# A change to a kernel

A Trainium2 kernel in raw Bass. Each change is traced through the code before it is run; then its result is given, and at the end why.

## The inputs

From the reference program:

~~~python
kernel_name = 'mk_decoder_preln_d1_seqx_r4_526f86'
~~~

The reference program's inputs, by name, type and shape:

~~~text
x: float32 [4, 512, 512]
ctx_2048: float32 [4, 512, 512]
L0_attn_Wq: float32 [512, 512]
L0_attn_Wk: float32 [128, 512]
L0_attn_Wv: float32 [128, 512]
L0_attn_Wo: float32 [512, 512]
L0_ffn_w_gate: float32 [2048, 512]
L0_ffn_w_up: float32 [2048, 512]
L0_ffn_w_down: float32 [512, 2048]
~~~

## The kernel

This version passes the check below. Parts that the changes do not touch are left out, as marked.

~~~python
import numpy as np
import concourse.bass as bass
from concourse import mybir
from contextlib import ExitStack
F32 = mybir.dt.float32
F32R = mybir.dt.float32r
BF16 = mybir.dt.bfloat16
ALU = mybir.AluOpType
ACT = mybir.ActivationFunctionType
AX = mybir.AxisListType
P = 128
BATCH, SEQ, DIM = 4, 512, 512
TOKENS = BATCH * SEQ
TILES = TOKENS // P
TPB = SEQ // P
KD = DIM // P
HEADS, GROUPS, HDIM = 32, 8, 16
GSZ = HEADS // GROUPS
XHEADS, XROWS = 8, 64
FF = 2048
KF = FF // P
LN_EPS = 1e-5
Q_EPS = 1e-5
MAGIC = 12582912.0
NEG = -1e30
LOWEST = -3e38
STACK = 96
UNROLL = 4
XSLOTS = 6
def rounds(eng, n, body, peel=1, drain=1):
    for q in range(n + drain):
        for u in range(UNROLL):
            body(q, u)
def lagged(q, u, lag):
    r, s = (u - lag) // UNROLL, (u - lag) % UNROLL
    return q + r, s, UNROLL * (q + r) + s
def live(i, n):
    return not isinstance(i, int) or 0 <= i < n
def due(value):
    return not isinstance(value, int) or value > 0
class Store:
    def __init__(self, nc, ctx, phase, sems_ctx):
        self.nc, self.ctx, self.phase, self.sems_ctx = nc, ctx, phase, sems_ctx
    def sb(self, name, shape, dt=F32):
        return self.ctx.enter_context(self.nc.sbuf_tensor(f"{self.phase}_{name}", shape, dt))
    def ps(self, name, shape, dt=F32):
        return self.ctx.enter_context(self.nc.psum_tensor(f"{self.phase}_{name}", shape, dt))
    def sem(self, name):
        return self.sems_ctx.enter_context(self.nc.semaphore(f"{self.phase}_{name}"))
    def sems(self, name, n=UNROLL):
        return [self.sem(f"{name}{k}") for k in range(n)]
def project_qkv(nc, io, scr, keep):
    with ExitStack() as ctx:
        m = Store(nc, ctx, "a", keep["semaphores"])
        NQ = DIM // P
        NT = NQ + 1
        W = DIM + 2 * P
# ... lines 58 to 63 left out
        parts = m.sb("parts", [P, NT, 3, SEQ], BF16)
        rest = m.sb("rest", [P, 2, SEQ])
        wst = m.sb("wst", [P, 3, FF]); absjunk = m.sb("absjunk", [P, 2, FF], BF16)
# ... lines 67 to 70 left out
        pv = m.ps("pv", [P, TPB, P])
        wraw_in, wof_in = m.sem("wraw_in"), m.sem("wof_in")
        consts, ident_z = m.sem("consts"), m.sem("ident_z")
        ones_set = m.sem("ones_set")
# ... lines 75 to 81 left out
        wst_in = m.sems("wst_in", 3)
        abs_done, total, scaled = m.sem("abs_done"), m.sem("total"), m.sem("scaled")
        block = ctx.enter_context(nc.Block())
# ... lines 85 to 87 left out
        def _(sp):
# ... lines 89 to 98 left out
            def body(b, more):
                for t in range(NT):
                    sp.wait_ge(part_l, NT * b + t + 1)
                    sp.wait_ge(part_m, NT * b + t + 1)
                    sp.wait_ge(part_h, NT * b + t + 1)
                    if t < NQ:
                        dst = scr["qp"][:, bass.ds(DIM * b + P * t, P), :]
                    else:
                        dst = scr["kp"][:, bass.ds(P * b, P), :]
                    sp.dma_start(dst.rearrange("s r c -> r s c"), parts[:, t, :, :]).then_inc(parts_out[t], 16)
                    if more and t in (1, 2, 3):
                        load_ffn(b + 1, t - 1)
# ... lines 111 to 121 left out
        def _(pool):
# ... lines 123 to 128 left out
            for name in ("ident", "identb"):
                nc.gpsimd.affine_select(out=keep[name][:], in_=keep[name][:], compare_op=ALU.not_equal, fill=1.0,
                                        base=0, pattern=[[-1, P]], channel_multiplier=1)
            nc.gpsimd.affine_select(out=keep["mask_qk"][:, SEQ - P:], in_=keep["mask_qk"][:, SEQ - P:],
                                    compare_op=ALU.is_ge, fill=NEG, base=0, pattern=[[-1, P]], channel_multiplier=1)
            nc.gpsimd.affine_select(out=keep["mask_kq"][:], in_=keep["mask_kq"][:], compare_op=ALU.is_ge, fill=NEG,
                                    base=0, pattern=[[0, GSZ], [1, P]], channel_multiplier=-1).then_inc(consts, 1)
# ... lines 136 to 143 left out
            def body(b):
                for t in range(NT):
                    g = NT * b + t
                    pool.wait_ge(rest_done, g + 1)
                    if due(16 * b):
                        pool.wait_ge(parts_out[t], 16 * b)
                    if due(g):
                        pool.wait_ge(part_l, g)
                    pool.sem_inc(keep["pool_passed"], 1)
                    nc.gpsimd.tensor_scalar(parts[:, t, 1, :], rest[:, (NT * b + t) % 2, :], 1.0, 0.0, ALU.mult,
                                            ALU.add).then_inc(part_m, 1)
                    pool.wait_ge(part_m, g + 1)
                    nc.gpsimd.tensor_tensor(parts[:, t, 2, :], rest[:, (NT * b + t) % 2, :], parts[:, t, 1, :],
                                            ALU.subtract).then_inc(part_l, 1)
# ... lines 158 to 217 left out
        def _(dve):
# ... lines 219 to 221 left out
            def norm(b):
# ... lines 223 to 225 left out
                for t in range(TPB):
                    dve.wait_ge(stat_done, TPB * b + t + 1)
                    dve.sem_inc(keep["dve_passed"], 1)
# ... lines 229 to 232 left out
                for t in range(TPB):
                    nc.vector.tensor_scalar(xn[:, t, :], x[:, t, :], mv[:, t, 0:1], rstd[:, t:t + 1], ALU.subtract,
                                            ALU.mult).then_inc(normed, 1)
            def split(b, k):
                dve.wait_ge(hi_done, KD * b + k + 1)
                nc.vector.tensor_tensor(xlo[:, b % 2, k, :], tr[k % 2][:], xhi[:, b % 2, k, :].bitcast(F32),
                                        ALU.subtract).then_inc(lo_done, 1)
            def remainder(b, t):
# ... lines 241 to 244 left out
                nc.vector.tensor_tensor(rest[:, g % 2, :], pj[t][:], parts[:, t, 0, :], ALU.subtract).then_inc(rest_done, 1)
# ... lines 246 to 249 left out
            nc.vector.tensor_tensor(wlo[:], wraw[:], whi[:].bitcast(F32), ALU.subtract).then_inc(w_split, 1)
            split(0, 2)
            split(0, 3)
            for b in range(BATCH):
                more = b + 1 < BATCH
                if more:
                    norm(b + 1)
                else:
                    dve.wait_ge(wof_in, 16)
                    nc.vector.tensor_scalar(keep["wo_hi"][:], wof[:], 1.0, None, ALU.mult).then_inc(w_split, 1)
                    dve.wait_ge(w_split, 2)
                    nc.vector.tensor_tensor(keep["wo_lo"][:], wof[:], keep["wo_hi"][:].bitcast(F32), ALU.subtract)
# ... lines 262 to 272 left out
            nc.vector.reduce_sum(tsum[:], pv[:, 0, 0:3 * BATCH].rearrange("p (w b) -> p w b", w=3), AX.X).then_inc(scaled, 1)
            dve.wait_ge(scaled, 1)
            nc.vector.tensor_scalar(keep["wscale"][:], tsum[:], 1.0 / (FF * DIM), Q_EPS, ALU.mult, ALU.add).then_inc(scaled, 1)
            dve.wait_ge(scaled, 2)
            nc.vector.reciprocal(keep["winv"][:], keep["wscale"][:])
        @block.tensor
        def _(pe):
            pe.wait_ge(consts, 1)
            pe.wait_ge(ones_set, 1)
            def turn(b, k):
                if due(KD * b + k - 1):
                    pe.wait_ge(lo_done, KD * b + k - 1)
                for t in range(TPB):
                    last = nc.tensor.transpose(tr[k % 2][:, t * P:(t + 1) * P], xn[:, t, k * P:(k + 1) * P],
                                               keep["ident"][:])
                last.then_inc(transposed, 1)
            def turn_v(b):
                pe.wait_ge(v_read, b + 1)
                for t in range(TPB):
                    last = nc.tensor.transpose(pv[:, t, :], vts[:, t * P:(t + 1) * P], keep["ident"][:])
                last.then_inc(v_turned, 1)
            def tile(b, t):
                if t == NT:
                    if b > 0:
                        pe.wait_ge(v_kept, b)
                elif b > 0:
                    pe.wait_ge(rest_done, NT * (b - 1) + t + 1)
                bank = pj[t][:] if t < NT else pv[:].rearrange("p t c -> p (t c)")
                n = 0
                for k in range(KD):
                    for wp, xp in ((whi, xhi), (whi, xlo), (wlo, xhi)):
                        last = nc.tensor.matmul(bank, wp[:, k, t * P:(t + 1) * P], xp[:, b % 2, k, :], start=n == 0,
                                                stop=n == 3 * KD - 1)
                        n += 1
                last.then_inc(projected if t < NT else v_projected, 1)
            pe.wait_ge(normed, TPB)
            for k in range(KD):
                turn(0, k)
            pe.wait_ge(w_split, 1)
            for b in range(BATCH):
                more = b + 1 < BATCH
                pe.wait_ge(lo_done, KD * (b + 1))
                tile(b, 0)
                if b > 0:
                    turn_v(b - 1)
                tile(b, 1)
                tile(b, 2)
                if more:
                    pe.wait_ge(normed, TPB * (b + 2))
                    turn(b + 1, 0)
                    turn(b + 1, 1)
                tile(b, 3)
                if more:
                    turn(b + 1, 2)
                    turn(b + 1, 3)
                tile(b, 4)
                tile(b, 5)
            turn_v(BATCH - 1)
            pe.wait_ge(abs_done, 3 * BATCH)
            pe.wait_ge(v_kept, BATCH)
            nc.tensor.matmul(pv[:, 0, 0:3 * BATCH], ones[:], asum[:].rearrange("p w b -> p (w b)"), start=True,
# ... lines 334 to 340 stand in the diff
        ks = m.sb("ks", [P, UNROLL, SEQ], BF16)
        width = [SEQ - kb * P for kb in range(TPB)]
# ... lines 343 to 594 stand in the diff
                     io["ctx"][bass.ds(XROWS * head, XROWS), :]).then_inc(keep["k_in"][slot], 16)
def load_query_rows(sp, scr, keep, slot, head):
    for half in range(2):
        sp.dma_start(keep["qh"][half * XROWS:(half + 1) * XROWS, slot, :].bitcast(F32),
                     scr["xh"][bass.ds(XROWS * head, XROWS), :]).then_inc(keep["q_in"][slot], 16)
    sp.dma_start(keep["ql"][0:XROWS, slot, :].bitcast(F32), scr["xl"][bass.ds(XROWS * head, XROWS), :]).then_inc(keep["q_in"][slot], 16)
def output_projection(nc, io, scr, keep):
    with ExitStack() as ctx:
        m = Store(nc, ctx, "c", keep["semaphores"])
        o = m.sb("o", [P, UNROLL, DIM]); x = m.sb("x", [P, UNROLL, DIM])
        hi = m.sb("hi", [P, 2, KD, P], F32R); lo = m.sb("lo", [P, 2, KD, P], F32R)
        x1 = m.sb("x1", [P, UNROLL, DIM]); xn = m.sb("xn", [P, 2, DIM])
        xh = m.sb("xh", [P, UNROLL, DIM], F32R); xl = m.sb("xl", [P, UNROLL, DIM], F32R)
        stats = m.sb("stats", [P, 2, 6]); mv = m.sb("mv", [P, 2, 2]); rstd = m.sb("rstd", [P, 2])
        veps = m.sb("veps", [P, 2]); veps_done = m.sem("veps_done")
        tr = [m.ps(f"tr{k}", [P, KD, P]) for k in range(2)]; pj = [m.ps(f"pj{k}", [P, DIM]) for k in range(2)]
        ox_in, stored = m.sems("ox_in"), m.sems("stored")
        turned, hi_done, lo_done, projected = (m.sem(s) for s in ("turned", "hi_done", "lo_done", "projected"))
        x1_done, stat_done, aggr_done, rstd_done, normed = (m.sem(s) for s in ("x1_done", "stat", "aggr", "rstd", "normed"))
        xh_done, xl_done = m.sem("xh_done"), m.sem("xl_done")
        block = ctx.enter_context(nc.Block())
        @block.sync
        def _(sp):
            def body(q, u):
                i = UNROLL * q + u
                if live(i, TILES):
                    if due(i - UNROLL + 1):
                        sp.wait_ge(turned, i - UNROLL + 1)
                    sp.dma_start(o[:, u, :], scr["o"][bass.ds(P * i, P), :]).then_inc(ox_in[u], 16)
                    if due(i - UNROLL + 1):
                        sp.wait_ge(x1_done, i - UNROLL + 1)
                    sp.dma_start(x[:, u, :], io["x"][bass.ds(P * i, P), :]).then_inc(ox_in[u], 16)
            rounds(sp, TILES // UNROLL, body, drain=0)
            for i in range(2):
                load_context_rows(sp, io, keep, i, i)
            for s in range(UNROLL * XROWS // P):
                sp.wait_ge(stored[s], 48)
            for i in range(UNROLL):
                load_query_rows(sp, scr, keep, i, i)
        @block.gpsimd
        def _(pool):
            def body(q, u):
                _, s, j = lagged(q, u, 1)
                if live(j, TILES):
                    s = s % 2
                    pool.wait_ge(aggr_done, j + 1)
                    pool.sem_inc(keep["pool_passed"], 1)
                    nc.gpsimd.tensor_scalar(veps[:, s:s + 1], mv[:, s, 1:2], LN_EPS, None, ALU.add).then_inc(veps_done, 1)
                    pool.wait_ge(veps_done, j + 1)
                    nc.gpsimd.tensor_tensor(rstd[:, s:s + 1], veps[:, s:s + 1], keep["minus_half"][:, 0:1],
                                            ALU.pow).then_inc(rstd_done, 1)
            rounds(pool, TILES // UNROLL, body)
        @block.scalar
        def _(act):
            def body(q, u):
                i = UNROLL * q + u
                if live(i, TILES):
                    act.wait_ge(turned, i + 1)
                    if due(i - 1):
                        act.wait_ge(projected, i - 1)
                    nc.scalar.activation(hi[:, u % 2, :, :], tr[u % 2][:], ACT.Copy).then_inc(hi_done, 1)
                r, s, j = lagged(q, u, 2)
                if live(j, TILES):
                    act.wait_ge(normed, j + 1)
                    if due(48 * r):
                        act.wait_ge(stored[s], 48 * r)
                    nc.scalar.activation(xh[:, s, :], xn[:, s % 2, :], ACT.Copy).then_inc(xh_done, 1)
                r, s, j = lagged(q, u, 3)
                if live(j, TILES):
                    act.wait_ge(xl_done, j + 1)
                    for name, tile in (("x1", x1), ("xh", xh), ("xl", xl)):
                        act.dma_start(scr[name][bass.ds(P * j, P), :], tile[:, s, :].bitcast(F32)).then_inc(stored[s], 16)
            rounds(act, TILES // UNROLL, body, peel=2)
# ... lines 668 to 670 left out
        def _(dve):
            def body(q, u):
                i = UNROLL * q + u
                if live(i, TILES):
                    dve.wait_ge(hi_done, i + 1)
                    nc.vector.tensor_tensor(lo[:, u % 2, :, :], tr[u % 2][:], hi[:, u % 2, :, :].bitcast(F32),
                                            ALU.subtract).then_inc(lo_done, 1)
                r, s, j = lagged(q, u, 1)
                if live(j, TILES):
# ... lines 680 to 683 left out
                    nc.vector.tensor_tensor(x1[:, s, :], pj[s % 2][:], x[:, s, :], ALU.add).then_inc(x1_done, 1)
# ... lines 685 to 687 left out
                    dve.sem_inc(keep["dve_passed"], 1)
                    nc.vector.bn_aggr(mv[:, s % 2, :], stats[:, s % 2, :]).then_inc(aggr_done, 1)
                _, s, j = lagged(q, u, 2)
                if live(j, TILES):
                    dve.wait_ge(xh_done, j + 1)
                    nc.vector.tensor_tensor(xl[:, s, :], xn[:, s % 2, :], xh[:, s, :].bitcast(F32),
                                            ALU.subtract).then_inc(xl_done, 1)
                r, s, j = lagged(q, u, 1)
                if live(j, TILES):
                    dve.wait_ge(rstd_done, j + 1)
                    nc.vector.tensor_scalar(xn[:, s % 2, :], x1[:, s, :], mv[:, s % 2, 0:1], rstd[:, s % 2:s % 2 + 1],
                                            ALU.subtract, ALU.mult).then_inc(normed, 1)
            rounds(dve, TILES // UNROLL, body, peel=2)
        @block.tensor
        def _(pe):
            def body(q, u):
                i = UNROLL * q + u
                if live(i, TILES):
# ... lines 706 to 708 left out
                    for k in range(KD):
                        last = nc.tensor.transpose(tr[u % 2][:, k, :], o[:, u, k * P:(k + 1) * P], keep["ident"][:])
                    last.then_inc(turned, 1)
                r, s, j = lagged(q, u, 1)
                if live(j, TILES):
# ... lines 714 to 717 left out
                    for k in range(KD):
                        for xp, wp in ((hi, "wo_hi"), (hi, "wo_lo"), (lo, "wo_hi")):
                            last = nc.tensor.matmul(pj[s % 2][:], xp[:, s % 2, k, :], keep[wp][:, k, :], start=n == 0,
# ... lines 721 to 724 left out
def cross_attention(nc, io, scr, keep):
    STEPS = BATCH * XHEADS
    PAIRS = STEPS // 2
    H = XROWS
    SCALE = float(XROWS) ** -0.5
    BANKS = 3
    with ExitStack() as ctx:
# ... lines 732 to 738 left out
        mx = m.sb("mx", [P, 2, KD]); mrow = m.sb("mrow", [KD, UNROLL, P], F32R)
        rden = m.sb("rden", [P, 2, DIM]); y = m.sb("y", [P, 2, DIM]); x1 = m.sb("x1", [P, 2, DIM]); x2 = m.sb("x2", [P, 2, DIM])
        p1 = [m.ps(f"p1{k}", [P, DIM]) for k in range(BANKS)]
        p2 = [m.ps(f"p2{k}", [P, DIM]) for k in range(BANKS)]
        pn = m.ps("pn", [P, DIM]); pd = m.ps("pd", [P, DIM])
        k_in, q_in, vt_in, m_in = keep["k_in"], keep["q_in"], m.sems("vt_in", 2), m.sems("m_in")
# ... lines 745 to 747 left out
        p1_full, p1_used = m.sem("p1_full"), m.sem("p1_used")
        scores, exps, halved, totalled, summed, weighted = (m.sem(s) for s in ("scores", "exps", "halved", "totalled", "summed", "weighted"))
        rden_done, y_done, x2_done = m.sem("rden_done"), m.sem("y_done"), m.sem("x2_done")
        block = ctx.enter_context(nc.Block())
# ... lines 752 to 758 left out
        TURNED = 1
        def p1_before(i, k):
            if isinstance(i, int):
                return max(5 * i + k - 1, 0) if i < STEPS else 5 * STEPS - 1
            return 5 * i + k - 1
        def p1_bank(u, k):
            return p1[(5 * u + k) % BANKS]
        def p1_through_turned(i):
            return 5 * STEPS if isinstance(i, int) and i == STEPS - 1 else p1_before(i + 1, TURNED) + 1
        def use_of(block_index):
            return block_index if block_index == 0 else block_index + 1
        @block.sync
        def _(sp):
            def body(q, u):
# ... lines 773 to 812 left out
        def _(pool):
# ... lines 814 to 817 left out
            def body(q, u):
                _, s4, i4 = lagged(q, u, 4)
# ... lines 820 to 838 left out
        def _(act):
            def body(q, u):
                i = UNROLL * q + u
                _, s3, i3 = lagged(q, u, 3)
# ... lines 843 to 862 left out
        def _(dve):
            def body(q, u):
                _, s1, i1 = lagged(q, u, 1)
                r2, s2, i2 = lagged(q, u, 2)
                def maximum(n):
                    if live(i1, STEPS):
                        dve.wait_ge(p1_full, p1_before(i1, use_of(n)) + 1)
                        nc.vector.reduce_max(mx[:, s1 % 2, n:n + 1], p1_bank(u, use_of(n))[:], AX.X).then_inc(p1_used, 1)
# ... lines 871 to 911 left out
        def _(pe):
            def body(q, u):
                r1, s1, i1 = lagged(q, u, 1)
                _, s2, i2 = lagged(q, u, 2)
                r3, s3, i3 = lagged(q, u, 3)
                def first_scores(n):
                    if not live(i1, STEPS):
                        return
                    if n == 0:
                        pe.wait_ge(q_in[s1], 48 * (r1 + 1))
                        pe.wait_ge(kl_done, i1 + 1)
                    k = use_of(n)
                    near = 5 * u + k < 2 or isinstance(i1, int) and i1 == 0
                    before = p1_before(i1, k) - (1 if near else 2)
                    if due(before):
                        pe.wait_ge(p1_used, before)
                    nc.tensor.matmul(p1_bank(u, k)[:], qh[:, s1, n * P:(n + 1) * P], kk[:, s1, :], start=True,
                                     stop=True).then_inc(p1_full, 1)
                def second_scores(n):
# ... lines 931 to 941 left out
                    bank, blk = p2[g % BANKS], slice(n * P, (n + 1) * P)
                    nc.tensor.matmul(bank[:], kk[:, s3, blk], qh[:, s3, :], start=True, stop=False)
                    nc.tensor.matmul(bank[:], kh[:, s3, blk], ql[:, s3, :], start=False, stop=True).then_inc(scores, 1)
                def turn_maxima():
                    if live(i2, STEPS):
                        pe.wait_ge(p1_used, 5 * i2 + 4)
                        nc.tensor.transpose(p1_bank(u, TURNED)[0:KD, 0:P], mx[:, s2 % 2, :], keep["ident"][:]).then_inc(p1_full, 1)
                pr = first_pair(q, u) if u % 2 else last_pair(q, u)
                slots = (0, 1) if u in (1, 2) else (2, 3)
                def sum_probs():
# ... lines 952 to 956 left out
                    for a in slots:
                        last = nc.tensor.matmul(pd[a % 2 * H:(a % 2 + 1) * H, :], keep["ones64"][:], total[:, a, :], start=True, stop=True)
                    last.then_inc(summed, 1)
                def weigh(nb):
                    if not live(pr, PAIRS):
                        return
                    if nb == 0:
                        if due(pr):
                            pe.wait_ge(y_done, pr)
                        pe.wait_ge(vt_in[slots[0] // 2], 32 * (q if u == 2 else q - 1))
                    for a in slots:
                        last = nc.tensor.matmul(pn[a % 2 * H:(a % 2 + 1) * H, :], vt[:, a, nb, :], probs[:, a, nb, :],
                                                start=nb == 0, stop=nb == KD - 1, skip_group_check=True)
                    if nb == KD - 1:
                        last.then_inc(weighted, 1)
# ... lines 972 to 983 left out
    BANKS = 3
# ... lines 985 to 1002 left out
        S = {n: m.sem(n + "_ok") for n in names}
        block = ctx.enter_context(nc.Block())
        LAST = TILES + 4
# ... lines 1006 to 1147 left out
                    dve.sem_inc(keep["dve_passed"], 1)
# ... lines 1149 to 1195 left out
                        last = nc.tensor.matmul(pd[j % 2][:], ht[:, j % 2, k, :], keep["wd"][:, k, :], start=k == 0, stop=k == KF - 1)
                    last.then_inc(S["down"], 1)
def decoder(nc, io, out):
    scr = {
        "qp": nc.dram_tensor("q_parts", (3, TOKENS, SEQ), BF16).ap(),
        "kp": nc.dram_tensor("k_parts", (3, BATCH * P, SEQ), BF16).ap(),
        "o": nc.dram_tensor("attn_out", (TOKENS, DIM), F32).ap(),
        "x1": nc.dram_tensor("x1", (TOKENS, DIM), F32).ap(),
        "xh": nc.dram_tensor("x1_normed_high", (TOKENS, DIM), F32).ap(),
        "xl": nc.dram_tensor("x1_normed_low", (TOKENS, DIM), F32).ap(),
        "x2": nc.dram_tensor("x2", (TOKENS, DIM), F32).ap(),
    }
    with ExitStack() as ctx:
        def sb(name, shape, dt=F32):
            return ctx.enter_context(nc.sbuf_tensor(name, shape, dt))
        def sems(name, n):
            return [ctx.enter_context(nc.semaphore(f"{name}{k}")) for k in range(n)]
        keep = {
            "semaphores": ctx,
            "dve_passed": ctx.enter_context(nc.semaphore("dve_passed")), "pool_passed": ctx.enter_context(nc.semaphore("pool_passed")),
            "ident": sb("ident", [P, P]), "identb": sb("identb", [P, P], BF16), "ones64": sb("ones64", [P, XROWS]),
            "mask_qk": sb("mask_qk", [P, SEQ], BF16), "mask_kq": sb("mask_kq", [P, GSZ, P], BF16),
# ... lines 1218 to 1221 left out
        keep.update(wg=sb("wg", [P, KD, FF], BF16), wu=sb("wu", [P, KD, FF], BF16), wd=sb("wd", [P, KF, DIM], BF16))
        self_attention(nc, io, scr, keep)
        keep.update(k2=sb("k2", [P, 2, DIM]), qh=sb("qh", [P, UNROLL, DIM], F32R), ql=sb("ql", [P, UNROLL, DIM], F32R),
                    k_in=sems("k_in", 2), q_in=sems("q_in", UNROLL))
        output_projection(nc, io, scr, keep)
        keep.update(ffn_x=sb("ffn_x", [P, XSLOTS, DIM]), ffn_x_in=sems("ffn_x_in", UNROLL))
# ... lines 1228 to 1248 left out
    io = {k: nc.dram_tensor(f"in_{k}", a.shape, mybir.dt.from_np(a.dtype), kind="ExternalInput").ap() for k, a in arrays.items()}
# ... lines 1250 to 1253 left out
~~~

## The check

Each version is built for the chip and then run in the instruction-level simulator with its race detector on. The run must end, and the outputs must be finite and agree with the reference within bounds. A version can fail by a data race, a semaphore race, a deadlock, NaN or inf, wrong values, a read of memory that it has not written, or a refusal by the build. The simulator fills memory that was never written with NaN and refuses most reads of bytes that still belong to an earlier tile.

## Change 1, to the kernel above

~~~diff
--- before.py
+++ after.py
@@ -334,7 +334,7 @@
                              stop=True).then_inc(total, 1)
 def self_attention(nc, io, scr, keep):
     STEPS = BATCH * GROUPS
-    BANKS = 3
+    BANKS1, BANKS2 = 4, 3
     with ExitStack() as ctx:
         m = Store(nc, ctx, "b", keep["semaphores"])
         qs = m.sb("qs", [P, UNROLL, GSZ, SEQ], BF16)
@@ -343,252 +343,235 @@
         at = [GSZ * sum(width[:kb]) for kb in range(TPB)]
         probs = m.sb("probs", [P, 2, GSZ * sum(width)])
         mx = m.sb("mx", [P, 2, GSZ * TPB]); mrow = m.sb("mrow", [GSZ * TPB, UNROLL, 2, P], BF16)
-        junk = m.sb("junk", [P, UNROLL, SEQ], BF16)
-        vs = m.sb("vs", [P, 2, TPB, 2 * HDIM])
+        junk = m.sb("junk", [P, 2 * UNROLL, SEQ], BF16)
         osb = m.sb("osb", [P, 2, SEQ]); rec = m.sb("rec", [P, 2, TPB, GSZ]); o = m.sb("o", [P, UNROLL, TPB, GSZ * HDIM])
-        CH = 2048
+        CH, PART = 2048, 512
         wst = m.sb("wst", [P, 2, CH])
-        p1 = [m.ps(f"p1{k}", [P, SEQ]) for k in range(BANKS)]
-        p2 = [m.ps(f"p2{k}", [P, SEQ]) for k in range(BANKS)]
-        pv = m.ps("pv", [P, SEQ]); pt = m.ps("pt", [P, TPB, GSZ, 2 * HDIM])
+        p1 = [m.ps(f"p1{k}", [P, SEQ]) for k in range(BANKS1)]
+        p2 = [m.ps(f"p2{k}", [P, SEQ]) for k in range(BANKS2)]
+        pv = m.ps("pv", [P, SEQ])
         stacks_in, m_in, o_out = m.sems("stacks_in"), m.sems("m_in"), m.sems("o_out")
         ones_set = m.sem("ones_set")
         p1_full, p1_used = m.sem("p1_full"), m.sem("p1_used")
         m_high = m.sem("m_high")
         scores, exps = m.sem("scores"), m.sem("exps")
-        v_slot, weighted, osb_full = m.sem("v_slot"), m.sem("weighted"), m.sem("osb_full")
-        o_turned, rec_done, o_ready = m.sem("o_turned"), m.sem("rec_done"), m.sem("o_ready")
-        wst_in, wq1, wq2, wq3 = m.sems("wst_in", 2), m.sem("wq1"), m.sem("wq2"), m.sem("wq3")
+        weighted, osb_full = m.sem("weighted"), m.sem("osb_full")
+        rec_done, o_ready = m.sem("rec_done"), m.sem("o_ready")
+        wst_in, wq1, wq2 = m.sems("wst_in", 2), m.sem("wq1"), m.sem("wq2")
         block = ctx.enter_context(nc.Block())
+        LAST = STEPS + 5
         BLOCKS = GSZ * TPB
-        USES, TURNED = BLOCKS + 1, 3
-        def use_of(block):
-            return block if block < TURNED else block + 1
-        def p1_bank(u, k):
-            return p1[(USES * u + k) % BANKS]
-        def p1_before(i, k):
-            if isinstance(i, int):
-                if i == 0:
-                    return k if k < TURNED else k - 1
-                if i == STEPS:
-                    return USES * STEPS - 1
-            return USES * i + k - 1
-        def p1_released(i, u, k):
-            near = USES * u + k < 2 or isinstance(i, int) and i == 0
-            return p1_before(i, k) - (1 if near else 2)
         STACK_LOADS = 6
         HEADROWS = GSZ * HDIM
-        EXPS = [(kb, j, SEQ // width[kb]) for kb in range(TPB) for j in range(0, GSZ, SEQ // width[kb])]
+        UNITS = []
+        for j in range(0, GSZ, 2):
+            UNITS += [((j, 0, 0), (j, 2, P)), ((j, 3, 0),), ((j, 1, 0), (j + 1, 1, 2 * P)), ((j + 1, 0, 0), (j + 1, 2, P)), ((j + 1, 3, 0),)]
+        NU = len(UNITS)
+        OUT, TURN = "out", "turn"
+        ORDER = [0, 1, OUT, 2, TURN] + list(range(3, NU))
+        USE = {}
+        for i in range(LAST):
+            for k in ORDER:
+                if 0 <= i - (4 if k == OUT else 1 if k == TURN else 0) < STEPS:
+                    USE[i, k] = len(USE)
+        def p1_bank(i, k):
+            return p1[USE[i, k] % BANKS1]
+        EXPS = []
+        for kb in range(TPB):
+            EXPS.append((kb, 0, GSZ, 0, P))
+            rest = width[kb] - P
+            if rest:
+                EXPS += [(kb, j, SEQ // rest, P, rest) for j in range(0, GSZ, SEQ // rest)]
         EXPS_OF = [sum(e[0] <= kb for e in EXPS) for kb in range(TPB)]
+        NE = len(EXPS)
         def pblock(s, kb):
             return probs[:, s, at[kb]:at[kb] + GSZ * width[kb]].rearrange("p (j w) -> p j w", j=GSZ)
         @block.sync
         def _(sp):
-            def body(q, u):
-                i = UNROLL * q + u
-                if live(i, STEPS):
-                    if due(len(EXPS) * (i - UNROLL + 1)):
-                        sp.wait_ge(scores, len(EXPS) * (i - UNROLL + 1))
+            for i in range(LAST):
+                s, g = i % BATCH, i // BATCH
+                if i < STEPS:
+                    if due(NE * (i - UNROLL + 1)):
+                        sp.wait_ge(scores, NE * (i - UNROLL + 1))
                     first = 0
                     for qpart, count in ((0, 3), (1, 2), (2, 1)):
                         rows = slice(first * HDIM, (first + count) * HDIM)
-                        src = scr["qp"][qpart, bass.ds(DIM * u + HEADROWS * q, HEADROWS), :].rearrange("(r j) c -> r (j c)", r=HDIM)
-                        sp.dma_start(qs[rows, u, :, :].rearrange("p j c -> p (j c)"),
-                                     src.unsqueeze(1).broadcast_to([HDIM, count, GSZ * SEQ])).then_inc(stacks_in[u], 16)
-                        sp.dma_start(ks[rows, u, :], scr["kp"][0:count, bass.ds(P * u + HDIM * q, HDIM), :]
-                                     .rearrange("s r c -> r s c")).then_inc(stacks_in[u], 16)
+                        src = scr["qp"][qpart, bass.ds(DIM * s + HEADROWS * g, HEADROWS), :].rearrange("(r j) c -> r (j c)", r=HDIM)
+                        sp.dma_start(qs[rows, s, :, :].rearrange("p j c -> p (j c)"),
+                                     src.unsqueeze(1).broadcast_to([HDIM, count, GSZ * SEQ])).then_inc(stacks_in[s], 16)
+                        sp.dma_start(ks[rows, s, :], scr["kp"][0:count, bass.ds(P * s + HDIM * g, HDIM), :]
+                                     .rearrange("s r c -> r s c")).then_inc(stacks_in[s], 16)
                         first += count
-                r, s, j = lagged(q, u, 2)
-                if live(j, STEPS):
-                    sp.wait_ge(p1_used, p1_before(j + 1, TURNED) + 1)
+                j = i - 2
+                if 0 <= j < STEPS:
+                    sp.wait_ge(p1_used, USE[j + 1, TURN] + 1)
                     for part in range(2):
-                        sp.dma_start(qs[STACK + part:STACK + part + 1, s, :, :].rearrange("p j c -> p (j c)"),
-                                     mrow[:, s, part, :]).then_inc(m_in[s], 16)
-            rounds(sp, STEPS // UNROLL, body)
+                        sp.dma_start(qs[STACK + part:STACK + part + 1, j % UNROLL, :, :].rearrange("p j c -> p (j c)"),
+                                     mrow[:, j % UNROLL, part, :]).then_inc(m_in[j % UNROLL], 16)
         @block.gpsimd
         def _(pool):
-            n = 0
-            for w, (name, dst) in enumerate((("w_gate", keep["wg"]), ("w_up", keep["wu"]), ("w_down", keep["wd"]))):
-                flat = dst[:].rearrange("p k n -> p (k n)")
-                inv = keep["winv"][:, w:w + 1]
-                chunks = KD * FF // CH
-                def quantise(c, s, count):
-                    out = flat[:, bass.ds(CH * c, CH)]
-                    nc.gpsimd.tensor_scalar(wst[:, s, :], wst[:, s, :], inv, MAGIC, ALU.mult, ALU.add).then_inc(wq1, 1)
-                    pool.wait_ge(wq1, count + 1)
-                    nc.gpsimd.tensor_scalar(out, wst[:, s, :], MAGIC, None, ALU.subtract).then_inc(wq2, 1)
-                    pool.wait_ge(wq2, count + 1)
-                    nc.gpsimd.tensor_scalar(out, out, 1.0, -1.0, ALU.min, ALU.max).then_inc(wq3, 1)
-                def load(c, s, count):
-                    if due(count - 1):
-                        pool.wait_ge(wq2, count - 1)
-                    pool.dma_start(wst[:, s, :], io[name][:, bass.ds(CH * c, CH)]).then_inc(wst_in[s], 16)
-                base = w * chunks
-                if w == 0:
-                    pool.wait_ge(stacks_in[0], 16 * STACK_LOADS)
-                load(0, 0, base)
-                for c in range(chunks):
-                    if c + 1 < chunks:
-                        load(c + 1, (c + 1) % 2, base + c + 1)
-                    pool.wait_ge(wst_in[c % 2], 16 * ((base + c) // 2 + 1))
-                    quantise(c, c % 2, base + c)
+            weights = (("w_gate", keep["wg"]), ("w_up", keep["wu"]), ("w_down", keep["wd"]))
+            LOADS = KD * FF // CH
+            PARTS = CH // PART
+            def load(c):
+                w, name = c // LOADS, weights[c // LOADS][0]
+                if due(PARTS * (c - 1)):
+                    pool.wait_ge(wq2, PARTS * (c - 1))
+                pool.dma_start(wst[:, c % 2, :], io[name][:, bass.ds(CH * (c % LOADS), CH)]).then_inc(wst_in[c % 2], 16)
+            def quantise(t):
+                c, part = divmod(t, PARTS)
+                if part == 0:
+                    if c + 1 < 3 * LOADS:
+                        load(c + 1)
+                    pool.wait_ge(wst_in[c % 2], 16 * (c // 2 + 1))
+                w = c // LOADS
+                raw = wst[:, c % 2, PART * part:PART * (part + 1)]
+                start = CH * (c % LOADS) + PART * part
+                out = weights[w][1][:].rearrange("p k n -> p (k n)")[:, start:start + PART]
+                nc.gpsimd.tensor_scalar(raw, raw, keep["winv"][:, w:w + 1], MAGIC, ALU.mult, ALU.add).then_inc(wq1, 1)
+                pool.wait_ge(wq1, t + 1)
+                nc.gpsimd.tensor_scalar(out, raw, MAGIC, None, ALU.subtract).then_inc(wq2, 1)
+                pool.wait_ge(wq2, t + 1)
+                nc.gpsimd.tensor_scalar(out, out, 1.0, -1.0, ALU.min, ALU.max)
+            pool.wait_ge(stacks_in[0], 16 * STACK_LOADS)
+            load(0)
+            for t in range(3 * LOADS * PARTS):
+                quantise(t)
         @block.scalar
         def _(act):
-            def body(q, u):
-                _, s2, i2 = lagged(q, u, 2)
-                _, s3, i3 = lagged(q, u, 3)
+            for i in range(LAST):
+                j, j3, j4 = i - 2, i - 3, i - 4
                 def exponential(n):
-                    if not live(i2, STEPS):
+                    if not 0 <= j < STEPS:
                         return
-                    kb, j0, nj = EXPS[n]
-                    w = width[kb]
-                    if n == 0 and due(i2 - 1):
-                        act.wait_ge(weighted, i2 - 1)
-                    act.wait_ge(scores, len(EXPS) * i2 + n + 1)
-                    nc.scalar.activation(pblock(s2 % 2, kb)[:, j0:j0 + nj, :],
-                                         p2[(len(EXPS) * s2 + n) % BANKS][:, 0:nj * w].rearrange("p (j c) -> p j c", j=nj),
+                    kb, j0, nj, c, w = EXPS[n]
+                    if n == 0 and due(j - 1):
+                        act.wait_ge(weighted, j - 1)
+                    act.wait_ge(scores, NE * j + n + 1)
+                    nc.scalar.activation(pblock(j % 2, kb)[:, j0:j0 + nj, c:c + w],
+                                         p2[(NE * j + n) % BANKS2][:, 0:nj * w].rearrange("p (j c) -> p j c", j=nj),
                                          ACT.Exp, scale=float(HDIM) ** -0.5).then_inc(exps, 1)
-                for n in range(8):
+                for n in range(5):
                     exponential(n)
-                if live(i3, STEPS):
-                    act.wait_ge(weighted, i3 + 1)
-                    if due(i3 - 1):
-                        act.wait_ge(o_turned, i3 - 1)
-                    nc.scalar.activation(osb[:, s3 % 2, :], pv[:], ACT.Copy).then_inc(osb_full, 1)
-                for n in range(8, len(EXPS)):
+                if 0 <= j3 < STEPS:
+                    act.wait_ge(weighted, j3 + 1)
+                    if due(j3 - 1):
+                        act.wait_ge(p1_full, USE[j3 + 2, OUT] + 1)
+                    nc.scalar.activation(osb[:, j3 % 2, :], pv[:], ACT.Copy).then_inc(osb_full, 1)
+                for n in range(5, NE):
                     exponential(n)
-                r, s, i = lagged(q, u, 4)
-                if live(i, STEPS):
-                    act.wait_ge(o_ready, i + 1)
-                    act.dma_start(scr["o"][SEQ * s:SEQ * (s + 1), bass.ds(HEADROWS * r, HEADROWS)].rearrange("(t p) c -> p t c", p=P),
+                if 0 <= j4 < STEPS:
+                    s, g = j4 % BATCH, j4 // BATCH
+                    act.wait_ge(o_ready, j4 + 1)
+                    act.dma_start(scr["o"][SEQ * s:SEQ * (s + 1), bass.ds(HEADROWS * g, HEADROWS)].rearrange("(t p) c -> p t c", p=P),
                                   o[:, s, :, :]).then_inc(o_out[s], 16)
-            rounds(act, STEPS // UNROLL, body, peel=2)
             for s in range(UNROLL):
                 act.wait_ge(o_out[s], 16 * (STEPS // UNROLL))
         @block.vector
         def _(dve):
             nc.vector.memset(ks[STACK:P, :, :], 1.0).then_inc(ones_set, 1)
-            def body(q, u):
-                i = UNROLL * q + u
-                r1, s1, i1 = lagged(q, u, 1)
-                r2, s2, i2 = lagged(q, u, 2)
-                r4, s4, i4 = lagged(q, u, 4)
-                def maximum(block):
-                    if not live(i, STEPS):
-                        return
-                    qt, k = block % TPB, use_of(block)
-                    w = (qt + 1) * P
-                    dve.wait_ge(p1_full, p1_before(i, k) + 1)
-                    dve.sem_inc(keep["dve_passed"], 1)
-                    nc.vector.tensor_tensor_reduce(out=junk[:, block % UNROLL, 0:w], in0=p1_bank(u, k)[:, 0:w],
-                                                   in1=keep["mask_qk"][:, SEQ - w:], scale=1.0, scalar=LOWEST,
-                                                   op0=ALU.add, op1=ALU.max, accum_out=mx[:, u % 2, block:block + 1]).then_inc(p1_used, 1)
-                for block in range(TURNED):
-                    maximum(block)
-                if live(i1, STEPS):
-                    bank = p1_bank(u, TURNED)[0:BLOCKS, 0:P]
-                    dve.wait_ge(p1_full, p1_before(i, TURNED) + 1)
-                    if due(32 * r1):
-                        dve.wait_ge(m_in[s1], 32 * r1)
-                    nc.vector.tensor_scalar(mrow[:, s1, 0, :], bank, -1.0, None, ALU.mult).then_inc(m_high, 1)
-                    dve.wait_ge(m_high, i1 + 1)
-                    nc.vector.scalar_tensor_tensor(out=mrow[:, s1, 1, :], in0=bank, scalar=-1.0, in1=mrow[:, s1, 0, :],
-                                                   op0=ALU.mult, op1=ALU.subtract).then_inc(p1_used, 1)
-                for block in range(TURNED, BLOCKS):
-                    maximum(block)
-                    if block == 8 and live(i4, STEPS):
-                        dve.wait_ge(o_turned, i4 + 1)
-                        nc.vector.reciprocal(rec[:, s4 % 2, :, :], pt[:, :, :, HDIM]).then_inc(rec_done, 1)
-                    if block == 10 and live(i4, STEPS):
-                        dve.wait_ge(rec_done, i4 + 1)
-                        if due(16 * r4):
-                            dve.wait_ge(o_out[s4], 16 * r4)
-                        nc.vector.tensor_tensor(o[:, s4, :, :].rearrange("p t (j d) -> p t j d", j=GSZ), pt[:, :, :, 0:HDIM],
-                                                rec[:, s4 % 2, :, :].unsqueeze(3).broadcast_to([P, TPB, GSZ, HDIM]),
+            for i in range(LAST):
+                for k in ORDER:
+                    if (i, k) not in USE:
+                        continue
+                    bank = p1_bank(i, k)
+                    dve.wait_ge(p1_full, USE[i, k] + 1)
+                    if k == OUT:
+                        j = i - 4
+                        turned = bank[:].rearrange("p (t j d) -> p t j d", t=TPB, j=GSZ)
+                        nc.vector.reciprocal(rec[:, j % 2, :, :], turned[:, :, :, HDIM]).then_inc(rec_done, 1)
+                        dve.wait_ge(rec_done, j + 1)
+                        if due(16 * (j // UNROLL)):
+                            dve.wait_ge(o_out[j % UNROLL], 16 * (j // UNROLL))
+                        nc.vector.tensor_tensor(o[:, j % UNROLL, :, :].rearrange("p t (j d) -> p t j d", j=GSZ), turned[:, :, :, 0:HDIM],
+                                                rec[:, j % 2, :, :].unsqueeze(3).broadcast_to([P, TPB, GSZ, HDIM]),
                                                 ALU.mult).then_inc(o_ready, 1)
-                    if block == 13 and live(i2, STEPS):
-                        if due(i2 - 1):
-                            dve.wait_ge(weighted, i2 - 1)
-                        nc.vector.tensor_scalar(vs[:, s2 % 2, :, :], keep["v"][:, bass.ds(GROUPS * s2 + r2, 1), :, :].rearrange("p o t d -> p (o t) d"),
-                                                1.0, None, ALU.mult).then_inc(v_slot, 1)
-            rounds(dve, STEPS // UNROLL, body, peel=2)
+                        dve.sem_inc(p1_used, 1)
+                    elif k == TURN:
+                        j = i - 1
+                        maxima = bank[0:BLOCKS, 0:P]
+                        if due(32 * (j // UNROLL)):
+                            dve.wait_ge(m_in[j % UNROLL], 32 * (j // UNROLL))
+                        nc.vector.tensor_scalar(mrow[:, j % UNROLL, 0, :], maxima, -1.0, None, ALU.mult).then_inc(m_high, 1)
+                        dve.wait_ge(m_high, j + 1)
+                        nc.vector.scalar_tensor_tensor(out=mrow[:, j % UNROLL, 1, :], in0=maxima, scalar=-1.0, in1=mrow[:, j % UNROLL, 0, :],
+                                                       op0=ALU.mult, op1=ALU.subtract).then_inc(p1_used, 1)
+                    else:
+                        for n, (j, qt, c) in enumerate(UNITS[k]):
+                            w, col = (qt + 1) * P, TPB * j + qt
+                            dve.sem_inc(keep["dve_passed"], 1)
+                            best = nc.vector.tensor_tensor_reduce(out=junk[:, 2 * ((NU * i + k) % BANKS1) + n, 0:w], in0=bank[:, c:c + w],
+                                                                  in1=keep["mask_qk"][:, SEQ - w:], scale=1.0, scalar=LOWEST,
+                                                                  op0=ALU.add, op1=ALU.max, accum_out=mx[:, i % 2, col:col + 1])
+                        best.then_inc(p1_used, 1)
         @block.tensor
         def _(pe):
-            def body(q, u):
-                i = UNROLL * q + u
-                _, s1, i1 = lagged(q, u, 1)
-                r2, s2, i2 = lagged(q, u, 2)
-                _, s3, i3 = lagged(q, u, 3)
-                _, s4, i4 = lagged(q, u, 4)
-                if isinstance(i, int) and i == 0:
-                    pe.wait_ge(ones_set, 1)
-                def first_scores(block):
-                    if not live(i, STEPS):
+            pe.wait_ge(ones_set, 1)
+            for i in range(LAST):
+                j2, j3, j4 = i - 2, i - 3, i - 4
+                def bank_free(k):
+                    if due(USE[i, k] - BANKS1 + 1):
+                        pe.wait_ge(p1_used, USE[i, k] - BANKS1 + 1)
+                def first_scores(k):
+                    if not i < STEPS:
                         return
-                    j, qt = divmod(block, TPB)
-                    w, k = (qt + 1) * P, use_of(block)
-                    if block == 0:
-                        pe.wait_ge(stacks_in[u], 16 * STACK_LOADS * (q + 1))
-                    if due(p1_released(i, u, k)):
-                        pe.wait_ge(p1_used, p1_released(i, u, k))
-                    nc.tensor.matmul(p1_bank(u, k)[:, 0:w], qs[0:STACK, u, j, qt * P:(qt + 1) * P], ks[0:STACK, u, 0:w],
-                                     start=True, stop=True).then_inc(p1_full, 1)
+                    s = i % UNROLL
+                    if k == 0:
+                        pe.wait_ge(stacks_in[s], 16 * STACK_LOADS * (i // UNROLL + 1))
+                    bank_free(k)
+                    for j, qt, c in UNITS[k]:
+                        w = (qt + 1) * P
+                        last = nc.tensor.matmul(p1_bank(i, k)[:, c:c + w], qs[0:STACK, s, j, qt * P:(qt + 1) * P], ks[0:STACK, s, 0:w],
+                                                start=True, stop=True)
+                    last.then_inc(p1_full, 1)
                 def turn_maxima():
-                    if live(i1, STEPS):
-                        pe.wait_ge(p1_used, p1_released(i, u, TURNED) if live(i, STEPS) else p1_before(i, TURNED))
-                        nc.tensor.transpose(p1_bank(u, TURNED)[0:BLOCKS, 0:P], mx[:, s1 % 2, :], keep["ident"][:]).then_inc(p1_full, 1)
+                    if 0 <= i - 1 < STEPS:
+                        pe.wait_ge(p1_used, USE[i - 1, NU - 1] + 1)
+                        bank_free(TURN)
+                        nc.tensor.transpose(p1_bank(i, TURN)[0:BLOCKS, 0:P], mx[:, (i - 1) % 2, :], keep["ident"][:]).then_inc(p1_full, 1)
+                def turn_outputs():
+                    if 0 <= j4 < STEPS:
+                        pe.wait_ge(osb_full, j4 + 1)
+                        bank_free(OUT)
+                        for t in range(TPB):
+                            last = nc.tensor.transpose(p1_bank(i, OUT)[:, t * P:(t + 1) * P], osb[:, j4 % 2, t * P:(t + 1) * P], keep["ident"][:])
+                        last.then_inc(p1_full, 1)
                 def second_scores(n):
-                    if not live(i2, STEPS):
+                    if not 0 <= j2 < STEPS:
                         return
-                    kb, j0, nj = EXPS[n]
-                    w = width[kb]
-                    unit = len(EXPS) * s2 + n
+                    kb, j0, nj, c, w = EXPS[n]
+                    s, unit = j2 % UNROLL, NE * j2 + n
                     if n == 0:
-                        pe.wait_ge(m_in[s2], 32 * (r2 + 1))
-                    read = len(EXPS) * i2 + n - (1 if unit < 2 else 2)
-                    if due(read):
-                        pe.wait_ge(exps, read)
-                    bank = p2[unit % BANKS][:, 0:nj * w]
-                    nc.tensor.matmul(bank, ks[0:STACK + 2, s2, kb * P:(kb + 1) * P], qs[0:STACK + 2, s2, j0:j0 + nj, kb * P:],
-                                     start=True, stop=False)
-                    nc.tensor.matmul(bank.rearrange("p (j c) -> p j c", j=nj)[:, :, 0:P], keep["identb"][:],
-                                     keep["mask_kq"][:, 0:nj, :], start=False, stop=True).then_inc(scores, 1)
-                def weigh(kb, part=0, parts=1):
-                    if not live(i3, STEPS):
+                        pe.wait_ge(m_in[s], 32 * (j2 // UNROLL + 1))
+                    if due(unit - BANKS2 + 1):
+                        pe.wait_ge(exps, unit - BANKS2 + 1)
+                    bank = p2[unit % BANKS2][:, 0:nj * w]
+                    last = nc.tensor.matmul(bank, ks[0:STACK + 2, s, kb * P:(kb + 1) * P],
+                                            qs[0:STACK + 2, s, j0:j0 + nj, kb * P + c:kb * P + c + w], start=True, stop=c > 0)
+                    if c == 0:
+                        last = nc.tensor.matmul(bank, keep["identb"][:], keep["mask_kq"][:].rearrange("p j c -> p (j c)"), start=False, stop=True)
+                    last.then_inc(scores, 1)
+                def weigh(kb):
+                    if not 0 <= j3 < STEPS:
                         return
-                    if kb == 0 and part == 0:
-                        if due(i3):
-                            pe.wait_ge(osb_full, i3)
-                        pe.wait_ge(v_slot, i3 + 1)
-                    if part == 0:
-                        pe.wait_ge(exps, len(EXPS) * i3 + EXPS_OF[kb])
-                    w = width[kb] // parts
+                    if kb == 0 and due(j3):
+                        pe.wait_ge(osb_full, j3)
+                    pe.wait_ge(exps, NE * j3 + EXPS_OF[kb])
+                    v = keep["v"][:, GROUPS * (j3 % BATCH) + j3 // BATCH, kb, :]
                     for j in range(GSZ):
-                        last = nc.tensor.matmul(pv[2 * HDIM * j:2 * HDIM * (j + 1), kb * P + part * w:kb * P + (part + 1) * w],
-                                                vs[:, s3 % 2, kb, :], pblock(s3 % 2, kb)[:, j, part * w:(part + 1) * w],
+                        last = nc.tensor.matmul(pv[2 * HDIM * j:2 * HDIM * (j + 1), kb * P:], v, pblock(j3 % 2, kb)[:, j, :],
                                                 start=kb == 0, stop=kb == TPB - 1, skip_group_check=True)
                     if kb == TPB - 1:
                         last.then_inc(weighted, 1)
-                def turn_outputs():
-                    if not live(i4, STEPS):
-                        return
-                    pe.wait_ge(osb_full, i4 + 1)
-                    if due(i4):
-                        pe.wait_ge(o_ready, i4)
-                    for t in range(TPB):
-                        last = nc.tensor.transpose(pt[:, t, :, :].rearrange("p j d -> p (j d)"), osb[:, s4 % 2, t * P:(t + 1) * P],
-                                                   keep["ident"][:])
-                    last.then_inc(o_turned, 1)
-                S, W = second_scores, weigh
-                behind = (((S, 0),), ((turn_outputs,),), ((S, 1),), ((S, 2),), ((W, 0),), ((S, 3),), ((S, 4),), ((W, 1, 0, 2),),
-                          ((S, 5),), ((W, 1, 1, 2),), ((S, 6),), ((S, 7),), ((W, 2),), ((W, 3), (S, 8),), ((S, 9),), ((S, 10),))
-                for block in range(BLOCKS):
-                    if block == TURNED:
-                        turn_maxima()
-                    first_scores(block)
-                    for step, *args in behind[block]:
-                        step(*args)
-            rounds(pe, STEPS // UNROLL, body, peel=2)
+                F, S, W = first_scores, second_scores, weigh
+                F(0); S(0); F(1); S(1)
+                turn_outputs()
+                F(2); S(2)
+                turn_maxima()
+                F(3); S(3)
+                F(4); S(4)
+                W(0); W(1); W(2); W(3)
+                F(5); S(5); F(6); S(6); F(7); S(7); F(8); S(8); F(9); S(9); S(10)
 def load_context_rows(sp, io, keep, slot, head):
     for half in range(2):
         sp.dma_start(keep["k2"][half * XROWS:(half + 1) * XROWS, slot, :],
~~~

### Trace

1. The diff, in order.
- `BANKS1, BANKS2 = 4, 3`: p1 takes four PSUM banks, p2 three; `pt` goes and `pv` stays.
- `junk` doubles to 8 slots; `vs` and the semaphores `v_slot`, `o_turned`, `wq3` go; `PART = 512` is new.
- `UNITS`, `ORDER`, `USE`: p1 uses are numbered over all steps, and output turns enter the p1 ring.
- `EXPS` splits off the diagonal part; `NE` is its length.
- sync: an unrolled loop, with the m DMA waiting on `USE[j + 1, TURN] + 1`.
- gpsimd: quantising in parts of 512.
- scalar: the osb wait moves to `p1_full`.
- vector: paired maxima, and OUT and TURN uses in order.
- tensor: new issue order; `keep["v"]` feeds `weigh` directly.

2. Space. PSUM is 4 + 3 + 1 = 8 banks of 2 KiB, exactly the partition. SBUF: junk grows 4·512·2 = 4096 bytes, and vs frees 2·4·32·4 = 1024, so +3072 per partition. The total cannot be formed, since allocations are left out.

3. Units. For j=0: k0 is (0,0) at columns 0..128 and (0,2) at 128..512; k1 is (0,3) over 512; k2 is (0,1) at 0..256 and (1,1) at 256..512; k3 and k4 repeat for head 1. NU = 10, and all 16 (j, qt) appear once. Two `start=True` matmuls share a bank: the Trainium skill's PSUM page says first_mm clears bits and not data, and nothing accumulates here, so the first result survives.

4. EXPS. kb=0: 1 + 4 = 5; kb=1 (rest 256): 1 + 2; kb=2 (rest 128): 1 + 1; kb=3: 1. NE = 11, matching S(0)..S(10). Each output is at most 512 columns. The diagonal unit has nj·w = 512, equal to the flattened mask. For c > 0 there is one matmul with `stop=True`, and `last.then_inc(scores, 1)` counts once either way.

5. Issue order. PE does F0, F1, OUT, F2, TURN, F3..F9, which is `ORDER`. Step 0 has 10 uses (0..9), step 1 has 11, steps 4..31 have 12. Step 32 has OUT and TURN; steps 33..35 have OUT; step 36 has none. DVE skips what is not in `USE`. TURN for j=31 exists as `USE[32, TURN]`, which sync asks for at i=33. No key is missing.

6. Could waits form a cycle? S(0) of step i needs `m_in` from sync iteration i, which first waits for `scores` of step i-4, issued by PE in step i-2. W(0) needs `exps` through 11·j3 + 11 at most, done by ACT in step i-1. ACT pauses after 5 exponentials for `weighted` j3+1, while PE issues S0..S4 before W: S4 needs exps 11·j + 2, available. S5 then needs 11·j + 3. OUT at i needs `osb_full` j4+1 from ACT iteration i-1. The chain always goes back to earlier work.

7. osb reuse. `USE[j3 + 2, OUT] + 1` names the turn of output j3-2, the last reader of slot j3%2, so that wait is right. probs: `weighted` j-1 covers pair member j-2. pv: `osb_full` j3 covers the previous copy.

8. junk, mx, mrow, rec. A junk slot returns after four units, at least four uses later; the PE matmul before it waited `p1_used` for that use. mx[i%2] is rewritten at i+2, after a p1_full that follows the turn in PE order, and matmuls complete in program order. mrow waits `m_in` 32·(j//4). rec returns two outputs later, after the `rec_done` wait of the output in between.

9. gpsimd. `load(c+1)` waits wq2 ≥ 4·c, so chunk c-1, the same slot, is fully read. Within a part, wq1 and wq2 order the three instructions. The final in-place clamp no longer increments, but wq3 had no printed waiter in this phase. Closed.

10. `keep["v"]`. The indexing [P, slot, kb, 32 columns] agrees with the removed copy's `bass.ds(GROUPS * s2 + r2, 1)`. Its dtype is in left-out lines; probs is F32, so a narrower v would be a question that cannot be settled here.

11. The ring release. `bank_free` waits `p1_used ≥ USE - 3`, so uses up to USE-4 must be released. For maxima the increment sits on the last reduce; for TURN on the second mrow write, after `m_high`. For OUT the lines are `ALU.mult).then_inc(o_ready, 1)` and then `dve.sem_inc(p1_used, 1)`. Is the second an end-of-read signal? The multiply reads `turned[:, :, :, 0:HDIM]`, in the p1 bank. The increment is a separate instruction, and no `dve.wait_ge(o_ready, j + 1)` stands between. The PSUM page says a sequencer instruction waits only for earlier ones to be dispatched, and that an increment on a trailing nop is no completion signal.

12. Followed with numbers. Uses: step 0 has 0..9, step 1 10..20, step 2 21..31, step 3 32..42, step 4 starts at 43. So `USE[4, OUT]` = 45, bank 45 % 4 = 1. Then k=2 is 46, TURN 47, k=3 48, k=4 49, bank 1 again. F(4) waits p1_used ≥ 46. `rec_done` proves uses 0..44 and the reciprocal finished; the loose increment makes 46 while the multiply may still be reading bank 1.

13. Does another PE wait before F(4) cover the multiply? F(2) waits 43, TURN waits `USE[3, 9] + 1` = 43 and 44, F(3) waits 45: all before OUT's release. S(2) and S(3) wait on `exps`, from ACT. `o_ready` is awaited only by ACT, for the store. So the write of F(4) into bank 1 and the DVE read are unordered, and it recurs at every step from 4 to 31. In the tail, at i=32 to 35, fewer uses follow.

14. Could the loose increment also make a semaphore race? Increments before it are complete through `rec_done`, and later ones come from instructions issued after it, so the count reaches 46 in only one way. The fault is in the data order. On hardware it is also a bank collision.

15. Weighing. Banks, counts, slots and waits close except for OUT's release. The separate `sem_inc` lets PE overwrite the turned outputs under the multiply. A race detector working from ordering should flag it; the remaining doubt is whether the simulator orders a standalone increment after the engine work ahead of it. The dtype of v is a lesser doubt. The forecast is a data race on a p1 bank.

Verdict before the run: it fails with a data race (chance of passing: 27 in 100).

### Result

The version failed with a data race.

~~~text
PsumBankConflict: PSUM bank conflict (core 0): PE WRITE(b_p11) and the earlier DVE READ(b_p11) both use PSUM bank 1, partitions 0-31, and nothing orders them: the earlier instruction is DVE instruction #236 and engine PE is only synchronized with DVE instructions through #235.
Prior Instruction I-2816 : DVE TensorTensor wait:S[b_rec_done]>=1 out=[dt.float32@b_o_set:[[1024, 128], [1, 256]]] in=[dt.float32@b_p11_set:[[512, 128], [32, 16], [1, 16]], dt.float32@b_rec_set:[[32, 128], [1, 16], [0, 16]]] op=AluOpType.mult  update:S[b_o_ready]++1
Current Instruction I-4532 :  PE Matmult wait:S[b_p1_used]>=46 out=[dt.float32@b_p11_set:[[512, 128], [1, 512]]] in=[dt.bfloat16@b_ks_set:[[2048, 96], [1, 512]], dt.bfloat16@b_qs_set+896:[[8192, 96], [1, 128]]] start_tensor_calc=True stop_tensor_calc=True tile_size=(128, 128) tile_position=(0, 0)  update:S[b_p1_full]++1
~~~

## Trying a fix

Steps 11 to 13 found this fault. The prior instruction is the OUT multiply, DVE #236, reading `b_p11`; the current one is F(4) of step 4, waiting `p1_used` >= 46. The loose `dve.sem_inc(p1_used, 1)` proves only #235, the reciprocal. The release has to follow `o_ready`.

~~~diff
--- before.py
+++ after.py
@@ -487,4 +487,5 @@
                                                 rec[:, j % 2, :, :].unsqueeze(3).broadcast_to([P, TPB, GSZ, HDIM]),
                                                 ALU.mult).then_inc(o_ready, 1)
+                        dve.wait_ge(o_ready, j + 1)
                         dve.sem_inc(p1_used, 1)
                     elif k == TURN:
~~~

The wait holds the standalone increment until the multiply has completed, so count 46 of `p1_used` now covers DVE #236 and F(4) is ordered behind its read of bank 1, at every later step too. `o_ready` comes from the multiply itself, so the wait can close no cycle, and counts and space stay as they are. The remaining risk is a fault hidden past step 4: the tail, wrong values, or left-out later phases. Chance of passing: 86 in 100.

The patched version passed the check.

The run confirms that the wait on `o_ready` cures the fault; the patched version was not run on a chip. The cause's "has to follow `o_ready`" is this patch's form: what must come before the release is the multiply's completion. The wait also holds DVE's next instruction until the multiply ends. The printed code of the change shows no other ring release to mend, and the feared later fault did not show.

## Why change 1 failed

The deciding rule is in the Trainium skill's PSUM page: a sequencer instruction's increment follows the dispatch of earlier engine work, not its completion. A release must ride on the reading instruction or come after its completion.

Before the change the multiply read `pt`, outside the p1 ring, and `pe.wait_ge(o_ready, i4)` guarded its reuse.

A chip is exposed too: a TensorE write meeting a VectorE read in one bank and quadrant is a `PSUM_COLLISION`. Whether the two overlap on a chip was not tested.

The trace in hindsight. The forecast was right. Step 11 decided it by asking whether `dve.sem_inc(p1_used, 1)` marks the end of the read; step 12 found the exact pair of uses, and step 13 rightly ruled out the other PE waits.

The result settles step 15's doubt: the checker does not order the standalone increment behind the multiply. Step 14's collision on hardware is a possibility that no run tested. Step 10 rested on left-out lines for the dtype of `keep["v"]`; the patched version leaves that operand alone and passes, so the check accepts it.

To carry over. When a change moves a result into a shared ring, such as a ring of PSUM banks, check that the ring's release is attached to the last instruction that reads the slot, or comes after that instruction's completion, for example behind a wait or on a drain. A separate semaphore increment after that reader, with nothing before it that waits for the completion, can release the slot too early.
